# A change to a kernel

A Trainium2 kernel in raw Bass. Each change is traced through the code before it is run; then its result is given, and at the end why.

## The inputs

The reference program's inputs, by name, type and shape:

~~~text
x: float32 [4, 256, 256]
ctx_512: float32 [4, 256, 64]
L0_xattn_Wq: float32 [64, 64]
L0_xattn_Wk: float32 [64, 64]
L0_xattn_gamma_raw: float32 []
L0_ffn_router_w: float32 [8, 256]
L0_ffn_gate_w: float32 [8, 688, 256]
L0_ffn_up_w: float32 [8, 688, 256]
L0_ffn_down_w: float32 [8, 256, 688]
~~~

## The kernel

This version passes the check below. Parts that the changes do not touch are left out, as marked.

~~~python
import concourse.bass as bass
from concourse import mybir
from contextlib import ExitStack
F32 = mybir.dt.float32
F32R = mybir.dt.float32r
F16 = mybir.dt.float16
I32 = mybir.dt.int32
U32 = mybir.dt.uint32
ALU = mybir.AluOpType
ACT = mybir.ActivationFunctionType
AX = mybir.AxisListType
P = 128
B, N, D = 4, 256, 64
H = 256
TOK = B * N
NT = TOK // P
# ... lines 17 to 19 left out
E, F = 8, 688
KC = H // P
FCH = F // 2
FB = (F + P - 1) // P
FREST = F - (FB - 1) * P
GU_COLS = 2 * KC * F
W_COLS = GU_COLS + FB * H
MAXT = TOK // P
EPS = 1e-5
LOWEST = -3.4e38
SKIP = 4096.0
ROW = H + E
GU_PIECES = [(i * F, F) for i in range(2 * KC)]
D_PIECES = [(GU_COLS + i * (FB * H // 2), FB * H // 2) for i in range(2)]
PIECES = GU_PIECES + D_PIECES
POOL_PIECES = (3, 5)
DVE_PIECES = (0, 1, 2, 4)
SIM = [0, 1, 2, 3]
SUM, XNT, LOG, IDS = 4, 5, 6, 7
# ... lines 39 to 44 stand in the diff
        self.xg = [sb(f"xg{name}{i}", [P, ROW], F32) for i in range(gather_slots)]
        self.xt_hi = sb(f"xt_hi{name}", [P, KC, P], F32R)
        self.xt_lo = sb(f"xt_lo{name}", [P, KC, P], F32R)
        self.h = sb(f"h{name}", [P, FB * P], F32)
        self.y = sb(f"y{name}", [P, H], F32)
        self.from_rows = [sb(f"from_rows{name}{i}", [P, 1], U32) for i in range(gather_slots)]
        self.to_rows = sb(f"to_rows{name}", [P, 1], U32)
        self.gathered = [sem(f"gathered{name}{i}") for i in range(gather_slots)]
        self.from_listed = sem(f"from_listed{name}")
        self.to_listed = sem(f"to_listed{name}")
        self.x_transposed = sem(f"x_transposed{name}")
        self.x_hi_ready = sem(f"x_hi_ready{name}")
        self.x_ready = sem(f"x_ready{name}")
        self.gu_done = [sem(f"gu_done{name}{c}") for c in range(2)]
        self.silu_ready = [sem(f"silu_ready{name}{c}") for c in range(2)]
        self.h_ready = [sem(f"h_ready{name}{c}") for c in range(2)]
        self.h_transposed = [sem(f"h_transposed{name}{c}") for c in range(2)]
        self.ht_hi_ready = [sem(f"ht_hi_ready{name}{c}") for c in range(2)]
# ... lines 63 to 72 stand in the diff
    out_view = out.rearrange("b (r p) d -> p (b r) d", p=P)
    out_rows = out.rearrange("b n d -> (b n) d")
    scratch_view = scratch.rearrange("(j p) d -> p j d", p=P)
    ctx = ExitStack()
    with ctx:
        def sb(name, shape, dt):
            return ctx.enter_context(nc.sbuf_tensor(name, shape, dt))
        def sem(name):
            return ctx.enter_context(nc.semaphore(name))
        ps = ctx.enter_context(nc.psum_tensor("ps", [P, 8, 512], F32))
        xs = sb("xs", [P, NT, H], F32)
        x2 = sb("x2", [P, NT, H], F32)
        xn = sb("xn", [P, NT, ROW], F32)
        ctx_sb = sb("ctx_sb", [D, TOK], F32)
        wq_sb = sb("wq_sb", [D, D], F32)
        wk_sb = sb("wk_sb", [D, D], F32)
        qT = sb("qT", [D, TOK], F32)
        kT = sb("kT", [D, TOK], F32)
# ... lines 91 to 121 left out
        iota_hi = sb("iota_hi", [P, E * MAXT], F32)
        id1 = sb("id1", [P, NT], F32)
        lim = sb("lim", [P, MAXT], F32)
# ... lines 125 to 128 left out
        idxf = sb("idxf", [P, B, 2, TPB], F32)
        onehot = sb("onehot", [P, B, 2, TPB, E], F32)
        picked = sb("picked", [P, NT, E], F16)
        before = sb("before", [P, NT + 1, E], F16)
# ... lines 133 to 135 left out
        rank_i = sb("rank_i", [P, 2, TPB], I32)
        lo_i = sb("lo_i", [P, 2, TPB], I32)
        hi_i = sb("hi_i", [P, 2, TPB], I32)
        lo_f = sb("lo_f", [P, 2, TPB], F32)
        hi_f = sb("hi_f", [P, 2, TPB], F32)
        oh_lo = sb("oh_lo", [P, 2, TPB, P], F16)
        oh_hi = sb("oh_hi", [P, 2, TPB, E * MAXT], F16)
        id_hi = sb("id_hi", [P, 2, TPB, E * MAXT], F16)
        idm = sb("idm", [P, E * MAXT], F32)
        pad = sb("pad", [P, E * MAXT], F32)
        gather_ids = sb("gather_ids", [P, E * MAXT], U32)
        scatter_ids = sb("scatter_ids", [P, MAXT + E * MAXT], U32)
        counts = sb("counts", [P, E], F32)
        over = sb("over", [P, E, MAXT - 2], F32)
# ... lines 150 to 157 stand in the diff
        silu = [sb(f"silu{c}", [P, FCH], F32) for c in range(2)]
        ht_hi = sb("ht_hi", [P, FB, P], F32R)
        ht_lo = sb("ht_lo", [P, FB, P], F32R)
        A = TileClass("A", sb, sem, 2)
        Bc = TileClass("B", sb, sem, 2)
        C = TileClass("C", sb, sem, 1)
        x_loaded, ctx_loaded, small_loaded = sem("x_loaded"), sem("ctx_loaded"), sem("small_loaded")
        raw_loaded = [sem(f"raw_loaded{i}") for i in range(2)]
        w_hi_ready = [sem(f"w_hi_ready{i}") for i in range(2)]
        w_lo_gu = [sem(f"w_lo_gu{i}") for i in range(2)]
        w_lo_d = [sem(f"w_lo_d{i}") for i in range(2)]
        const_step, const_ready = sem("const_step"), sem("const_ready")
        cleared = sem("cleared")
        waits_passed = sem("waits_passed")
        proj_done, qk_ready = sem("proj_done"), sem("qk_ready")
        sim_done, sim_copied, sig_ready = sem("sim_done"), sem("sim_copied"), sem("sig_ready")
        gamma_ready, gamma_parts = sem("gamma_ready"), sem("gamma_parts")
        stats1_ready, ln1_ready, base_ready = sem("stats1_ready"), sem("ln1_ready"), sem("base_ready")
        pool_step, dve_step = sem("pool_step"), sem("dve_step")
        att_ready, sum_done, x2_ready = sem("att_ready"), sem("sum_done"), sem("x2_ready")
        stats2_ready, ln2_ready, xn_ready = sem("stats2_ready"), sem("ln2_ready"), sem("xn_ready")
        xnt_done, xnt_ready, logits_done = sem("xnt_done"), sem("xnt_ready"), sem("logits_done")
        diff_ready, prob_ready, row_ready = sem("diff_ready"), sem("prob_ready"), sem("row_ready")
# ... lines 181 to 186 stand in the diff
        def own_instruction(eng):
            eng.sem_inc(waits_passed, 1)
# ... lines 189 to 196 stand in the diff
                sp.dma_start(raw[slot][:, 0:KC * F], gate[e]).then_inc(raw_loaded[slot], 16)
                sp.dma_start(raw[slot][:, KC * F:GU_COLS], up[e]).then_inc(raw_loaded[slot], 16)
                sp.dma_start(raw[slot][:, GU_COLS:W_COLS - H], down[e]).then_inc(raw_loaded[slot], 16)
                sp.dma_start(raw[slot][0:FREST, W_COLS - H:W_COLS], down_rest[e]).then_inc(raw_loaded[slot], 16)
            sp.dma_start(ctx_sb[:], ctxT).then_inc(ctx_loaded, 16)
            sp.dma_start(wq_sb[:], wqT).then_inc(ctx_loaded, 16)
            sp.dma_start(wk_sb[:], wkT).then_inc(ctx_loaded, 16)
            sp.dma_start(xs[:], x_view).then_inc(x_loaded, 16)
            sp.dma_start(gam[:], gamma.partition_broadcast(P)).then_inc(small_loaded, 16)
            sp.dma_start(rw[:], routerT).then_inc(small_loaded, 16)
# ... lines 207 to 216 stand in the diff
                for s in range(2):
                    sp.wait_ge(w_lo_gu[s], 4 * q + 4)
                    sp.wait_ge(w_lo_d[s], 2 * q + 2)
                    e = 2 * q + s + 2
                    for dst, src in ((raw[s][:, 0:KC * F], gate), (raw[s][:, KC * F:GU_COLS], up),
                                     (raw[s][:, GU_COLS:W_COLS - H], down),
                                     (raw[s][0:FREST, W_COLS - H:W_COLS], down_rest)):
                        sp.dma_start(dst, src[bass.ds(e, 1)].rearrange("a p c -> p (a c)"))\
                          .then_inc(raw_loaded[s], 16)
        @block.tensor
        def _(pe):
# ... lines 228 to 233 left out
            for b in range(B):
# ... lines 235 to 240 left out
            for b in range(B):
                pe.wait_ge(att_ready, TPB * (b + 1))
                if b:
                    pe.wait_ge(x2_ready, b)
                for r in range(TPB):
                    o = ps[:, SUM, r * N:(r + 1) * N]
                    nc.tensor.matmul(o, ident[:], att[:, b * TPB + r, :], start=True, stop=False)
                    for c in range(TPB):
                        last = nc.tensor.matmul(ps[:, SUM, r * N + c * P:r * N + (c + 1) * P],
                                                att[:, b * TPB + c, r * P:(r + 1) * P], ident[:],
                                                start=False, stop=(c == TPB - 1))
                last.then_inc(sum_done, 1)
# ... lines 253 to 255 left out
                for r in range(TPB):
                    for k in range(KC):
                        last = nc.tensor.transpose(ps[:, XNT, (r * KC + k) * P:(r * KC + k + 1) * P],
                                                   xn[:, b * TPB + r, k * P:(k + 1) * P], ident[:])
                last.then_inc(xnt_done, 1)
# ... lines 261 to 263 left out
                for r in range(TPB):
                    for k in range(KC):
                        last = nc.tensor.matmul(ps[:, LOG, r * E:(r + 1) * E], xnT[:, r, k, :], rw[:, k, :],
                                                start=(k == 0), stop=(k == KC - 1))
                last.then_inc(logits_done, 1)
                pe.wait_ge(picked_ready, b + 1)
                j = slice(b * TPB, (b + 1) * TPB)
                o = ps[:, LOG, 64:64 + TPB * E]
                nc.tensor.matmul(o, earlier[:], picked[:, j, :].rearrange("p j e -> p (j e)"), start=True, stop=False)
                nc.tensor.matmul(o, ones_h[:], before[:, j, :].rearrange("p j e -> p (j e)"),
                                 start=False, stop=True).then_inc(rank_done, 1)
                if b == B - 1:
                    nc.tensor.matmul(ps[:, LOG, 128:128 + E], ones_h[:], before[:, NT, :],
                                     start=True, stop=True).then_inc(counts_done, 1)
                pe.wait_ge(ids_in_ready, b + 1)
                for c in range(2):
                    for r in range(TPB):
                        last = nc.tensor.matmul(ps[:, IDS, 0:E * MAXT], oh_lo[:, c, r, :], id_hi[:, c, r, :],
# ... lines 282 to 288 stand in the diff
                    last = nc.tensor.transpose(ps[:, XB, k * P:(k + 1) * P], t.xg[slot][:, k * P:(k + 1) * P], ident[:])
# ... lines 290 to 296 stand in the diff
                        hi_w, lo_w = w_hi[s][:, lo:lo + FCH], w_lo[s][:, lo:lo + FCH]
                        o = ps[:, bank, 0:FCH]
                        nc.tensor.matmul(o, t.xt_hi[:, k, :], hi_w, start=(k == 0), stop=False)
                        nc.tensor.matmul(o, t.xt_hi[:, k, :], lo_w, start=False, stop=False)
                        last = nc.tensor.matmul(o, t.xt_lo[:, k, :], hi_w, start=False, stop=(k == KC - 1))
# ... lines 302 to 308 stand in the diff
                    last.then_inc(t.h_transposed[i], 1)
            def down_product(t, n, s):
# ... lines 311 to 319 stand in the diff
                    nc.tensor.matmul(o, ht_hi[:, f, :], lo_w, start=False, stop=False)
                    last = nc.tensor.matmul(o, ht_lo[:, f, :], hi_w, start=False, stop=(f == FB - 1))
# ... lines 322 to 395 stand in the diff
            x_transpose(A, 0, 0, 1)
            with pe.Fori(0, E // 2 - 1) as q:
                expert(q, 0, False)
                expert(q, 1, False)
# ... lines 400 to 408 stand in the diff
            act.wait_ge(proj_done, 4)
            for half in range(2):
                nc.scalar.activation(qT[:, half * 512:(half + 1) * 512], ps[0:D, 4 + half, :], ACT.Copy,
                                     scale=1.0 / 16.0).then_inc(qk_ready, 1)
                nc.scalar.activation(kT[:, half * 512:(half + 1) * 512], ps[0:D, 6 + half, :], ACT.Copy)\
                  .then_inc(qk_ready, 1)
            for b in range(B):
                j = slice(b * TPB, (b + 1) * TPB)
                act.wait_ge(sim_done, TPB * (b + 1))
                nc.scalar.activation(sim[:, j, :], ps[:, SIM[b], :].rearrange("p (r n) -> p r n", r=TPB),
                                     ACT.Copy).then_inc(sim_copied, 1)
            act.wait_ge(small_loaded, 32)
            nc.scalar.activation(g_full[:], gam[:], ACT.Sigmoid).then_inc(gamma_ready, 1)
            for b in range(B):
# ... lines 423 to 432 left out
            for b in range(B):
                act.wait_ge(ln2_ready, b + 1)
                for r in range(TPB):
                    j = b * TPB + r
                    nc.scalar.activation(xn[:, j, 0:H], x2[:, j, :], ACT.Identity, scale=rstd2[:, j:j + 1],
                                         bias=nmr2[:, j:j + 1]).then_inc(xn_ready, 1)
                act.wait_ge(xnt_done, b + 1)
                if b:
                    act.wait_ge(logits_done, b)
                nc.scalar.activation(xnT[:], ps[:, XNT, :].rearrange("p (r k t) -> p r k t", r=TPB, k=KC), ACT.Copy)\
                  .then_inc(xnt_ready, 1)
                act.wait_ge(diff_ready, b + 1)
                js = slice(b * TPB, (b + 1) * TPB)
# ... lines 446 to 484 stand in the diff
                if s == 0:
                    with act.If(q > 0):
                        ht_high(Bc, e - 1)
                else:
                    ht_high(Bc, e - 1)
# ... lines 490 to 496 stand in the diff
                    gate_silu(C, n, 1)
                    if not last:
                        x_hi(A, e + 1)
                    gate_silu(Bc, e, 0)
                    ht_high(C, n)
                with act.Else():
                    ht_high(A, e)
                    if not last:
                        x_hi(A, e + 1)
                    gate_silu(Bc, e, 0)
# ... lines 507 to 513 stand in the diff
                expert(q, 1, False)
            expert(E // 2 - 1, 0, False)
            expert(E // 2 - 1, 1, True)
            ht_high(Bc, E - 1)
        @block.vector
        def _(dve):
            steps = [0]
            def step(ins):
                steps[0] += 1
                ins.then_inc(dve_step, 1)
# ... lines 524 to 526 left out
            for t in (A, Bc, C):
# ... lines 528 to 561 left out
            def residual(b):
# ... lines 563 to 566 left out
                nc.vector.scalar_tensor_tensor(x2[:, j, :], ps[:, SUM, :].rearrange("p (r n) -> p r n", r=TPB),
                                               g_half[:, 0:1], xs[:, j, :], ALU.mult, ALU.add).then_inc(x2_ready, 1)
                dve.wait_ge(x2_ready, b + 1)
                for r in range(TPB):
                    nc.vector.bn_stats(stats[:, b * TPB + r, :], x2[:, b * TPB + r, :]).then_inc(dve_step, 1)
# ... lines 572 to 575 left out
            def pick(b):
# ... lines 577 to 593 left out
                step(nc.vector.tensor_tensor(picked[:, j, :], onehot[:, b, 0], onehot[:, b, 1], ALU.add))
                for r in range(TPB):
                    t = b * TPB + r
                    ins = nc.vector.tensor_tensor(before[:, t + 1, :], before[:, t, :], picked[:, t, :], ALU.add)
# ... lines 598 to 605 left out
                nc.vector.tensor_tensor(xn[:, j, H:ROW], wsel[:, 0], wsel[:, 1], ALU.add).then_inc(row_ready, 1)
            def place(b):
# ... lines 608 to 614 left out
                step(nc.vector.tensor_reduce(rank[:], rsel[:], AX.X, ALU.add))
# ... lines 616 to 621 left out
                nc.vector.scalar_tensor_tensor(hi_f[:], idxf[:, b], float(MAXT), hi_i[:], ALU.mult, ALU.add)\
# ... lines 623 to 625 left out
                bl, bh = [P, 2, TPB, P], [P, 2, TPB, E * MAXT]
# ... lines 627 to 633 left out
            for b in range(B):
# ... lines 635 to 642 left out
            residual(B - 1)
            pick(B - 1)
            dve.wait_ge(counts_done, 1)
            step(nc.vector.tensor_copy(counts[:], ps[:, LOG, 128:128 + E]))
            bc = [P, E, MAXT - 2]
            step(nc.vector.tensor_tensor(over[:], counts[:, :, None].to_broadcast(bc),
                                         lim[:, None, 2:MAXT].to_broadcast(bc), ALU.is_gt))
            step(nc.vector.tensor_reduce(extra[:], over[:], AX.X, ALU.add))
            step(nc.vector.memset(extra_before[:, 0:1], 0.0))
            for e in range(1, E):
                step(nc.vector.tensor_tensor(extra_before[:, e:e + 1], extra_before[:, e - 1:e], extra[:, e - 1:e],
                                             ALU.add))
            step(nc.vector.tensor_scalar(extra_serial[:], extra[:], -1.0, 0.0, ALU.add, ALU.max))
# ... lines 656 to 662 stand in the diff
            nc.vector.tensor_scalar(pad[:], ps[:, IDS, 0:E * MAXT], 0.0, SKIP, ALU.is_equal, ALU.mult)\
              .then_inc(dve_step, 1)
            steps[0] += 2
# ... lines 666 to 698 stand in the diff
                    for i in pieces:
                        dve.wait_ge(w_hi_ready[1 - s], len(PIECES) * (q + s) + i + 1)
# ... lines 701 to 714 stand in the diff
                    with dve.If(q > 0):
                        ht_low(Bc, e - 1)
                else:
                    ht_low(Bc, e - 1)
                split_next(0)
                hidden(A, e, 1)
# ... lines 721 to 736 stand in the diff
                    hidden(Bc, e, 0)
# ... lines 738 to 744 stand in the diff
                    if not last:
# ... lines 746 to 754 stand in the diff
                expert(q, 1, False)
# ... lines 756 to 762 stand in the diff
            def step(ins):
                steps[0] += 1
                ins.then_inc(pool_step, 1)
                pool.wait_ge(pool_step, steps[0])
            nc.gpsimd.memset(ones_f[:], 1.0).then_inc(const_step, 1)
            nc.gpsimd.memset(ones_h[:], 1.0).then_inc(const_step, 1)
            nc.gpsimd.memset(minus_half[:], -0.5).then_inc(const_step, 1)
            pool.wait_ge(const_step, 3)
            nc.gpsimd.affine_select(out=ident[:], in_=ones_f[:], compare_op=ALU.is_equal, fill=0.0, base=0,
                                    pattern=[[-1, P]], channel_multiplier=1).then_inc(const_step, 1)
# ... lines 773 to 777 left out
            nc.gpsimd.iota(iota_hi[:], pattern=[[1, E * MAXT]], base=0, channel_multiplier=0, **imprecise)\
              .then_inc(const_step, 1)
            nc.gpsimd.iota(id1[:], pattern=[[P, NT]], base=1, channel_multiplier=1, **imprecise).then_inc(const_step, 1)
            nc.gpsimd.iota(lim[:], pattern=[[P, MAXT]], base=0, channel_multiplier=0, **imprecise).then_inc(const_step, 1)
            pool.wait_ge(const_step, 10)
            pool.sem_inc(const_ready, 1)
            pool.wait_ge(gamma_ready, 1)
            nc.gpsimd.tensor_scalar(g_half[:], g_full[:], 0.5, 0.0, ALU.mult, ALU.add).then_inc(gamma_parts, 1)
            nc.gpsimd.tensor_scalar(g_rest[:], g_full[:], -1.0, 1.0, ALU.mult, ALU.add).then_inc(gamma_parts, 1)
            nc.gpsimd.tensor_scalar(g_neg[:], g_full[:], 1.0, -1.0, ALU.mult, ALU.add).then_inc(gamma_parts, 1)
            pool.wait_ge(stats1_ready, NT)
            pool.wait_ge(gamma_parts, 3)
            step(nc.gpsimd.tensor_scalar(ve[:], mv1[:, :, 1], 1.0, EPS, ALU.mult, ALU.add))
            step(nc.gpsimd.tensor_tensor(rstd[:], ve[:], minus_half[:], ALU.pow))
            nc.gpsimd.tensor_scalar(ln_scale[:], rstd[:], g_rest[:, 0:1], 1.0, ALU.mult, ALU.add).then_inc(ln1_ready, 1)
            step(nc.gpsimd.tensor_tensor(lnb[:], rstd[:], mv1[:, :, 0], ALU.mult))
            nc.gpsimd.tensor_scalar(ln_bias[:], lnb[:], g_neg[:, 0:1], 0.0, ALU.mult, ALU.add).then_inc(ln1_ready, 1)
            def split_lo(slot, uses, i):
                pool.wait_ge(w_hi_ready[slot], len(PIECES) * uses + i + 1)
                nc.gpsimd.tensor_tensor(piece(w_lo[slot], i), piece(raw[slot], i), piece(w_hi[slot], i).bitcast(F32),
                                        ALU.subtract).then_inc((w_lo_gu if i < len(GU_PIECES) else w_lo_d)[slot], 1)
            for b in range(B):
                j = slice(b * TPB, (b + 1) * TPB)
                pool.wait_ge(stats2_ready, TPB * (b + 1))
                step(nc.gpsimd.tensor_scalar(ve2[:, j], mv2[:, j, 1], 1.0, EPS, ALU.mult, ALU.add))
# ... lines 803 to 808 stand in the diff
            def gather(t, n, e, tile, slot):
# ... lines 810 to 894 stand in the diff
    from concourse import mybir as my
    from concourse.bass_utils import run_bass_kernel_spmd as run
    a = {k: np.asarray(v) for k, v in inputs.items()}
    e, f, h = a["L0_ffn_gate_w"].shape
    kc = h // 128
    whole = f // 128 * 128
    down_t = a["L0_ffn_down_w"].transpose(0, 2, 1)
    def contraction_first(w):
        return w.reshape(e, f, kc, 128).transpose(0, 3, 2, 1).reshape(e, 128, kc * f)
    laid_out = {
# ... lines 905 to 924 left out
~~~

## The check

Each version is built for the chip and then run in the instruction-level simulator with its race detector on. The run must end, and the outputs must be finite and agree with the reference within bounds. A version can fail by a data race, a semaphore race, a deadlock, NaN or inf, wrong values, a read of memory that it has not written, or a refusal by the build. The simulator fills memory that was never written with NaN and refuses most reads of bytes that still belong to an earlier tile.

## Change 1, to the kernel above

~~~diff
--- before.py
+++ after.py
@@ -39,6 +39,8 @@
 GB, UB = [0, 2], [1, 3]
 TB = [4, 6]
 XB, YB = 5, 7
+def after(tiles):
+    return tiles + 1
 class TileClass:
     def __init__(self, name, sb, sem, gather_slots):
         self.name = name
@@ -63,10 +65,11 @@
         self.ht_ready = [sem(f"ht_ready{name}{c}") for c in range(2)]
         self.down_done = sem(f"down_done{name}")
         self.y_ready = sem(f"y_ready{name}")
-        self.scattered = [sem(f"scattered{name}{i}") for i in range(gather_slots)]
-    def wait_scattered_before(self, eng, q, s, back=0):
-        slot, tiles = {-1: (s, q + 1), 0: (1 - s, q + s), 1: (s, q)}[back]
-        eng.wait_ge(self.scattered[slot], 16 * tiles)
+    def start_counts(self, eng):
+        for s in (self.from_listed, self.to_listed, self.x_transposed, self.x_hi_ready, self.x_ready, *self.gu_done,
+                  *self.silu_ready, *self.h_ready, *self.h_transposed, *self.ht_hi_ready, *self.ht_ready,
+                  self.down_done, self.y_ready):
+            eng.sem_inc(s, 1)
 def xattn_moe_kernel(nc, x, ctxT, wqT, wkT, gamma, routerT, gate, up, down, down_rest, out):
     scratch = nc.dram_tensor("xn_rows", (TOK, ROW), F32, kind="Internal").ap()
     x_view = x.rearrange("b (r p) d -> p (b r) d", p=P)
@@ -150,8 +153,8 @@
         extra = sb("extra", [P, E], F32)
         extra_serial = sb("extra_serial", [P, E], F32)
         extra_before = sb("extra_before", [P, E], F32)
-        ctl = sb("ctl", [P, 4, E], I32)
-        EXTRA, SO_FAR, SERIAL, PIPED = range(4)
+        ctl = sb("ctl", [P, 3, E], I32)
+        EXTRA, SO_FAR, SERIAL = range(3)
         raw = [sb(f"raw{i}", [P, W_COLS], F32) for i in range(2)]
         w_hi = [sb(f"w_hi{i}", [P, W_COLS], F32R) for i in range(2)]
         w_lo = [sb(f"w_lo{i}", [P, W_COLS], F32R) for i in range(2)]
@@ -181,6 +184,7 @@
         picked_ready, rank_done, ids_in_ready = sem("picked_ready"), sem("rank_done"), sem("ids_in_ready")
         ids_done, counts_done, lists_ready = sem("ids_done"), sem("counts_done"), sem("lists_ready")
         x2_stored, rows_stored = sem("x2_stored"), sem("rows_stored")
+        landed = sem("landed")
         block = ctx.enter_context(nc.Block())
         def piece(w, i):
             return w[:, PIECES[i][0]:PIECES[i][0] + PIECES[i][1]]
@@ -189,8 +193,7 @@
         def load_control(eng, e):
             at = slice(e, e + 1) if isinstance(e, int) else bass.ds(e, 1)
             return [eng.value_load(ctl[0:1, row, at], min_val=0, max_val=top)
-                    for row, top in ((EXTRA, MAXT - 2), (SO_FAR, 2 * TOK // P), (SERIAL, MAXT - 3),
-                                     (PIPED, 2 * TOK // P))]
+                    for row, top in ((EXTRA, MAXT - 2), (SO_FAR, 2 * TOK // P), (SERIAL, MAXT - 3))]
         @block.sync
         def _(sp):
             def load_expert(e, slot):
@@ -207,10 +210,13 @@
             sp.wait_ge(cleared, 2)
             load_expert(0, 0)
             load_expert(1, 1)
+            for t in (A, Bc, C):
+                t.start_counts(sp)
             for b in range(B):
                 j = slice(b * TPB, (b + 1) * TPB)
-                sp.wait_ge(x2_ready, b + 1)
-                sp.dma_start(out_view[:, j, :], x2[:, j, :]).then_inc(x2_stored, 16)
+                if b < B - 1:
+                    sp.wait_ge(x2_ready, b + 1)
+                    sp.dma_start(out_view[:, j, :], x2[:, j, :]).then_inc(x2_stored, 16)
                 sp.wait_ge(row_ready, b + 1)
                 sp.dma_start(scratch_view[:, j, :], xn[:, j, :]).then_inc(rows_stored, 16)
             with sp.Fori(0, E // 2 - 1) as q:
@@ -282,7 +288,7 @@
                                                 start=(b == 0 and c == 0 and r == 0),
                                                 stop=(b == B - 1 and c == 1 and r == TPB - 1))
                 last.then_inc(ids_done, 1)
-            pe.wait_ge(lists_ready, 6)
+            pe.wait_ge(lists_ready, 5)
             def x_transpose(t, n, slot, gathers):
                 pe.wait_ge(t.gathered[slot], 16 * gathers)
                 for k in range(KC):
@@ -290,7 +296,7 @@
                 last.then_inc(t.x_transposed, 1)
             def gate_up(t, n, c, s):
                 if c == 0:
-                    pe.wait_ge(t.x_ready, n + 1)
+                    pe.wait_ge(t.x_ready, after(n + 1))
                 for bank, m in ((GB[c], 0), (UB[c], 1)):
                     for k in range(KC):
                         lo = (m * KC + k) * F + c * FCH
@@ -302,7 +308,7 @@
                 last.then_inc(t.gu_done[c], 1)
             def h_transpose(t, n):
                 for i, blocks in enumerate((range(0, 4), range(4, FB))):
-                    pe.wait_ge(t.h_ready[1 - i], n + 1)
+                    pe.wait_ge(t.h_ready[1 - i], after(n + 1))
                     for f in blocks:
                         last = nc.tensor.transpose(ps[:, TB[i], (f % 4) * P:(f % 4 + 1) * P],
                                                    t.h[:, f * P:(f + 1) * P], ident[:])
@@ -311,9 +317,9 @@
                 o = ps[:, YB, 0:H]
                 for f in range(FB):
                     if f == 0:
-                        pe.wait_ge(t.ht_ready[0], n + 1)
+                        pe.wait_ge(t.ht_ready[0], after(n + 1))
                     if f == 4:
-                        pe.wait_ge(t.ht_ready[1], n + 1)
+                        pe.wait_ge(t.ht_ready[1], after(n + 1))
                     lo = GU_COLS + f * H
                     hi_w, lo_w = w_hi[s][:, lo:lo + H], w_lo[s][:, lo:lo + H]
                     nc.tensor.matmul(o, ht_hi[:, f, :], hi_w, start=(f == 0), stop=False)
@@ -322,74 +328,73 @@
                 last.then_inc(t.down_done, 1)
             def expert(q, s, last):
                 e = 2 * q + s
-                extras, so_far, serial, piped = load_control(pe, e)
+                extras, so_far, serial = load_control(pe, e)
                 pe.wait_ge(w_lo_gu[s], 4 * q + 4)
                 def previous_b_transpose():
                     h_transpose(Bc, e - 1)
-                def previous_b_down(c_count):
-                    pe.wait_ge(A.y_ready, e)
-                    pe.wait_ge(C.y_ready, c_count)
+                def previous_b_down():
+                    pe.wait_ge(A.y_ready, after(e))
+                    pe.wait_ge(C.y_ready, after(so_far))
                     down_product(Bc, e - 1, 1 - s)
-                with pe.If(serial > 0):
-                    pe.wait_ge(A.x_ready, e + 1)
-                    pe.wait_ge(Bc.h_ready[0], e)
-                    pe.wait_ge(Bc.h_ready[1], e)
-                    pe.wait_ge(A.y_ready, e)
-                    pe.wait_ge(w_lo_d[s], 2 * q + 2)
-                    own_instruction(pe)
-                    with pe.Fori(0, serial) as t:
-                        n = so_far + t
-                        pe.wait_ge(C.y_ready, n)
-                        x_transpose(C, n, 0, n + 1)
-                        gate_up(C, n, 0, s)
-                        gate_up(C, n, 1, s)
-                        h_transpose(C, n)
-                        down_product(C, n, s)
-                pe.wait_ge(A.x_ready, e + 1)
+                pe.wait_ge(A.x_ready, after(e + 1))
                 x_transpose(Bc, e, s, q + 1)
-                pe.wait_ge(Bc.h_ready[0], e)
+                pe.wait_ge(Bc.h_ready[0], after(e))
                 gate_up(A, e, 0, s)
                 if s == 0:
                     with pe.If(q > 0):
                         previous_b_transpose()
                 else:
                     previous_b_transpose()
-                pe.wait_ge(Bc.h_ready[1], e)
+                pe.wait_ge(Bc.h_ready[1], after(e))
                 gate_up(A, e, 1, s)
-                def b_down(c_count):
+                def b_down():
                     if s == 0:
                         with pe.If(q > 0):
-                            previous_b_down(c_count)
+                            previous_b_down()
                     else:
-                        previous_b_down(c_count)
+                        previous_b_down()
                 def next_a():
                     if not last:
-                        pe.wait_ge(Bc.x_ready, e + 1)
+                        pe.wait_ge(Bc.x_ready, after(e + 1))
                         x_transpose(A, e + 1, 1 - s, q + 1 + s)
                 with pe.If(extras > 0):
-                    n = piped
-                    pe.wait_ge(Bc.x_ready, e + 1)
+                    n = so_far
+                    pe.wait_ge(Bc.x_ready, after(e + 1))
                     x_transpose(C, n, 0, n + 1)
-                    b_down(n)
+                    b_down()
                     h_transpose(A, e)
                     gate_up(C, n, 0, s)
-                    pe.wait_ge(Bc.y_ready, e)
+                    pe.wait_ge(Bc.y_ready, after(e))
                     pe.wait_ge(w_lo_d[s], 2 * q + 2)
                     down_product(A, e, s)
                     gate_up(C, n, 1, s)
                     next_a()
-                    pe.wait_ge(C.h_ready[0], n + 1)
+                    pe.wait_ge(C.h_ready[0], after(n + 1))
                     gate_up(Bc, e, 0, s)
                     h_transpose(C, n)
                     gate_up(Bc, e, 1, s)
-                    pe.wait_ge(A.y_ready, e + 1)
+                    pe.wait_ge(A.y_ready, after(e + 1))
                     down_product(C, n, s)
+                    if not last:
+                        pe.wait_ge(A.x_ready, after(e + 2))
+                    with pe.If(serial > 0):
+                        pe.wait_ge(Bc.h_ready[0], after(e + 1))
+                        pe.wait_ge(Bc.h_ready[1], after(e + 1))
+                        own_instruction(pe)
+                        with pe.Fori(0, serial) as t:
+                            n = so_far + 1 + t
+                            pe.wait_ge(C.y_ready, after(n))
+                            x_transpose(C, n, 0, n + 1)
+                            gate_up(C, n, 0, s)
+                            gate_up(C, n, 1, s)
+                            h_transpose(C, n)
+                            down_product(C, n, s)
                 with pe.Else():
-                    b_down(so_far)
+                    b_down()
                     h_transpose(A, e)
                     next_a()
                     gate_up(Bc, e, 0, s)
-                    pe.wait_ge(Bc.y_ready, e)
+                    pe.wait_ge(Bc.y_ready, after(e))
                     pe.wait_ge(w_lo_d[s], 2 * q + 2)
                     down_product(A, e, s)
                     gate_up(Bc, e, 1, s)
@@ -400,9 +405,9 @@
             expert(E // 2 - 1, 0, False)
             expert(E // 2 - 1, 1, True)
             h_transpose(Bc, E - 1)
-            extras, so_far, _, _ = load_control(pe, E - 1)
-            pe.wait_ge(A.y_ready, E)
-            pe.wait_ge(C.y_ready, so_far + extras)
+            extras, so_far, _ = load_control(pe, E - 1)
+            pe.wait_ge(A.y_ready, after(E))
+            pe.wait_ge(C.y_ready, after(so_far + extras))
             down_product(Bc, E - 1, 1)
         @block.scalar
         def _(act):
@@ -446,39 +451,34 @@
                 nc.scalar.activation(prob[:, 0, js], diff[:, js], ACT.Sigmoid).then_inc(prob_ready, 1)
                 nc.scalar.activation(prob[:, 1, js], diff[:, js], ACT.Sigmoid, scale=-1.0).then_inc(prob_ready, 1)
             def x_hi(t, n):
-                act.wait_ge(t.x_transposed, n + 1)
+                act.wait_ge(t.x_transposed, after(n + 1))
                 nc.scalar.activation(t.xt_hi[:], ps[:, XB, 0:H].rearrange("p (k t) -> p k t", k=KC), ACT.Copy)\
                   .then_inc(t.x_hi_ready, 1)
             def gate_silu(t, n, c):
-                act.wait_ge(t.gu_done[c], n + 1)
+                act.wait_ge(t.gu_done[c], after(n + 1))
                 nc.scalar.activation(silu[c][:], ps[:, GB[c], 0:FCH], ACT.Silu).then_inc(t.silu_ready[c], 1)
             def ht_high(t, n):
                 for i, (f0, f1) in enumerate(((0, 4), (4, FB))):
-                    act.wait_ge(t.h_transposed[i], n + 1)
+                    act.wait_ge(t.h_transposed[i], after(n + 1))
                     nc.scalar.activation(ht_hi[:, f0:f1, :],
                                          ps[:, TB[i], 0:(f1 - f0) * P].rearrange("p (f t) -> p f t", t=P),
                                          ACT.Copy).then_inc(t.ht_hi_ready[i], 1)
             def expert(q, s, last):
                 e = 2 * q + s
-                extras, so_far, serial, piped = load_control(act, e)
+                extras, so_far, serial = load_control(act, e)
                 def split_next(*pieces):
                     if last:
                         return
                     for i in pieces:
                         if i == 0:
                             act.wait_ge(raw_loaded[1 - s], 64 * (q + s + 1))
-                            act.wait_ge(Bc.gu_done[1], e)
+                            act.wait_ge(Bc.gu_done[1], after(e))
+                            act.wait_ge(C.gu_done[1], after(so_far))
                         if i == len(GU_PIECES):
-                            act.wait_ge(Bc.down_done, e)
+                            act.wait_ge(Bc.down_done, after(e))
+                            act.wait_ge(C.down_done, after(so_far))
                         nc.scalar.activation(piece(w_hi[1 - s], i), piece(raw[1 - s], i), ACT.Copy)\
                           .then_inc(w_hi_ready[1 - s], 1)
-                with act.If(serial > 0):
-                    with act.Fori(0, serial) as t:
-                        n = so_far + t
-                        x_hi(C, n)
-                        gate_silu(C, n, 0)
-                        gate_silu(C, n, 1)
-                        ht_high(C, n)
                 x_hi(Bc, e)
                 split_next(0)
                 gate_silu(A, e, 0)
@@ -490,7 +490,7 @@
                 split_next(1)
                 gate_silu(A, e, 1)
                 with act.If(extras > 0):
-                    n = piped
+                    n = so_far
                     x_hi(C, n)
                     ht_high(A, e)
                     gate_silu(C, n, 0)
@@ -507,7 +507,14 @@
                 split_next(2, 3)
                 gate_silu(Bc, e, 1)
                 split_next(4, 5)
-            act.wait_ge(lists_ready, 6)
+                with act.If(serial > 0):
+                    with act.Fori(0, serial) as t:
+                        n = so_far + 1 + t
+                        x_hi(C, n)
+                        gate_silu(C, n, 0)
+                        gate_silu(C, n, 1)
+                        ht_high(C, n)
+            act.wait_ge(lists_ready, 5)
             x_hi(A, 0)
             with act.Fori(0, E // 2 - 1) as q:
                 expert(q, 0, False)
@@ -656,7 +663,6 @@
             nc.vector.tensor_copy(ctl[:, EXTRA, :], extra[:]).then_inc(lists_ready, 1)
             nc.vector.tensor_copy(ctl[:, SO_FAR, :], extra_before[:]).then_inc(lists_ready, 1)
             nc.vector.tensor_copy(ctl[:, SERIAL, :], extra_serial[:]).then_inc(lists_ready, 1)
-            nc.vector.tensor_tensor(ctl[:, PIPED, :], extra_before[:], extra_serial[:], ALU.add).then_inc(lists_ready, 1)
             place(B - 1)
             dve.wait_ge(ids_done, B)
             nc.vector.tensor_scalar(idm[:], ps[:, IDS, 0:E * MAXT], -1.0, 0.0, ALU.add, ALU.max).then_inc(dve_step, 1)
@@ -666,33 +672,30 @@
             dve.wait_ge(dve_step, steps[0])
             nc.vector.tensor_copy(gather_ids[:], idm[:]).then_inc(lists_ready, 1)
             nc.vector.tensor_tensor(scatter_ids[:, MAXT:], idm[:], pad[:], ALU.add).then_inc(lists_ready, 1)
-            dve.wait_ge(lists_ready, 6)
+            dve.wait_ge(lists_ready, 5)
             def x_lo(t, n):
-                dve.wait_ge(t.x_hi_ready, n + 1)
+                dve.wait_ge(t.x_hi_ready, after(n + 1))
                 nc.vector.tensor_tensor(t.xt_lo[:], ps[:, XB, 0:H].rearrange("p (k t) -> p k t", k=KC),
                                         t.xt_hi[:].bitcast(F32), ALU.subtract).then_inc(t.x_ready, 1)
             def hidden(t, n, c):
-                dve.wait_ge(t.silu_ready[c], n + 1)
-                dve.wait_ge(t.h_transposed[1], n)
+                dve.wait_ge(t.silu_ready[c], after(n + 1))
+                dve.wait_ge(t.h_transposed[1], after(n))
                 nc.vector.tensor_tensor(t.h[:, c * FCH:(c + 1) * FCH], silu[c][:], ps[:, UB[c], 0:FCH],
                                         ALU.mult).then_inc(t.h_ready[c], 1)
             def ht_low(t, n):
                 for i, (f0, f1) in enumerate(((0, 4), (4, FB))):
-                    dve.wait_ge(t.ht_hi_ready[i], n + 1)
+                    dve.wait_ge(t.ht_hi_ready[i], after(n + 1))
                     nc.vector.tensor_tensor(ht_lo[:, f0:f1, :],
                                             ps[:, TB[i], 0:(f1 - f0) * P].rearrange("p (f t) -> p f t", t=P),
                                             ht_hi[:, f0:f1, :].bitcast(F32), ALU.subtract).then_inc(t.ht_ready[i], 1)
-            def weigh(t, n, slot, e, q, s, back=0):
-                dve.wait_ge(t.down_done, n + 1)
-                if t is C:
-                    dve.wait_ge(C.scattered[0], 16 * n)
-                else:
-                    t.wait_scattered_before(dve, q, s, back)
+            def weigh(t, n, slot, e):
+                dve.wait_ge(t.down_done, after(n + 1))
+                dve.wait_ge(t.to_listed, after(n + 1))
                 nc.vector.tensor_scalar(t.y[:], ps[:, YB, 0:H], t.xg[slot][:, bass.ds(H + e, 1)], None,
                                         ALU.mult).then_inc(t.y_ready, 1)
             def expert(q, s, last):
                 e = 2 * q + s
-                extras, so_far, serial, piped = load_control(dve, e)
+                extras, so_far, serial = load_control(dve, e)
                 def split_next(*pieces):
                     if last:
                         return
@@ -701,14 +704,6 @@
                         nc.vector.tensor_tensor(piece(w_lo[1 - s], i), piece(raw[1 - s], i),
                                                 piece(w_hi[1 - s], i).bitcast(F32), ALU.subtract)\
                           .then_inc((w_lo_gu if i < len(GU_PIECES) else w_lo_d)[1 - s], 1)
-                with dve.If(serial > 0):
-                    with dve.Fori(0, serial) as t:
-                        n = so_far + t
-                        x_lo(C, n)
-                        hidden(C, n, 0)
-                        hidden(C, n, 1)
-                        ht_low(C, n)
-                        weigh(C, n, 0, e, q, s)
                 x_lo(Bc, e)
                 hidden(A, e, 0)
                 if s == 0:
@@ -721,16 +716,16 @@
                 def weigh_b():
                     if s == 0:
                         with dve.If(q > 0):
-                            weigh(Bc, e - 1, 1 - s, e - 1, q, s, back=1)
+                            weigh(Bc, e - 1, 1 - s, e - 1)
                     else:
-                        weigh(Bc, e - 1, 1 - s, e - 1, q, s, back=1)
+                        weigh(Bc, e - 1, 1 - s, e - 1)
                 with dve.If(extras > 0):
-                    n = piped
+                    n = so_far
                     x_lo(C, n)
                     weigh_b()
                     ht_low(A, e)
                     hidden(C, n, 0)
-                    weigh(A, e, s, e, q, s)
+                    weigh(A, e, s, e)
                     hidden(C, n, 1)
                     if not last:
                         x_lo(A, e + 1)
@@ -738,7 +733,7 @@
                     ht_low(C, n)
                     split_next(1)
                     hidden(Bc, e, 1)
-                    weigh(C, n, 0, e, q, s)
+                    weigh(C, n, 0, e)
                 with dve.Else():
                     weigh_b()
                     ht_low(A, e)
@@ -746,9 +741,17 @@
                         x_lo(A, e + 1)
                     split_next(1)
                     hidden(Bc, e, 0)
-                    weigh(A, e, s, e, q, s)
+                    weigh(A, e, s, e)
                     hidden(Bc, e, 1)
                 split_next(2, 4)
+                with dve.If(serial > 0):
+                    with dve.Fori(0, serial) as t:
+                        n = so_far + 1 + t
+                        x_lo(C, n)
+                        hidden(C, n, 0)
+                        hidden(C, n, 1)
+                        ht_low(C, n)
+                        weigh(C, n, 0, e)
             x_lo(A, 0)
             with dve.Fori(0, E // 2 - 1) as q:
                 expert(q, 0, False)
@@ -756,7 +759,7 @@
             expert(E // 2 - 1, 0, False)
             expert(E // 2 - 1, 1, True)
             ht_low(Bc, E - 1)
-            weigh(Bc, E - 1, 1, E - 1, E // 2 - 1, 1)
+            weigh(Bc, E - 1, 1, E - 1)
         @block.gpsimd
         def _(pool):
             steps = [0]
@@ -803,6 +806,8 @@
                 step(nc.gpsimd.tensor_tensor(rstd2[:, j], ve2[:, j], minus_half[:, j], ALU.pow))
                 step(nc.gpsimd.tensor_tensor(nm2[:, j], rstd2[:, j], mv2[:, j, 0], ALU.mult))
                 nc.gpsimd.tensor_scalar(nmr2[:, j], nm2[:, j], -1.0, 0.0, ALU.mult, ALU.add).then_inc(ln2_ready, 1)
+                if b == B - 1:
+                    pool.dma_start(out_view[:, j, :], x2[:, j, :]).then_inc(landed, 16)
                 if b < B - 1:
                     split_lo(0, 0, 2 * b)
                     split_lo(0, 0, 2 * b + 1)
@@ -810,85 +815,67 @@
                 own_instruction(pool)
                 nc.gpsimd.tensor_copy(t.from_rows[slot][:], gather_ids[:, bass.ds(e * MAXT + tile, 1)])\
                   .then_inc(t.from_listed, 1)
-                pool.wait_ge(t.from_listed, n + 1)
+                pool.wait_ge(t.from_listed, after(n + 1))
                 own_instruction(pool)
                 pool.indirect_dma_start(out=t.xg[slot][:], out_offset=None, in_=scratch,
                                         in_offset=bass.IndirectOffsetOnAxis(ap=t.from_rows[slot][:], axis=0))\
                     .then_inc(t.gathered[slot], 16)
-            def scatter(t, n, e, tile, slot):
+            def scatter(t, n, e, tile, scatters_before):
+                pool.wait_ge(landed, 16 * (scatters_before + 1))
                 own_instruction(pool)
                 nc.gpsimd.tensor_copy(t.to_rows[:], scatter_ids[:, bass.ds((e + 1) * MAXT + tile, 1)])\
                   .then_inc(t.to_listed, 1)
-                pool.wait_ge(t.to_listed, n + 1)
-                pool.wait_ge(t.y_ready, n + 1)
+                pool.wait_ge(t.to_listed, after(n + 1))
+                pool.wait_ge(t.y_ready, after(n + 1))
                 own_instruction(pool)
                 pool.indirect_dma_start(out=out_rows, in_=t.y[:], in_offset=None,
                                         out_offset=bass.IndirectOffsetOnAxis(ap=t.to_rows[:], axis=0),
                                         bounds_check=TOK - 1, oob_is_err=False, compute_op=ALU.add)\
-                    .then_inc(t.scattered[slot], 16)
-            pool.wait_ge(lists_ready, 6)
+                    .then_inc(landed, 16)
+            pool.wait_ge(lists_ready, 5)
             pool.wait_ge(rows_stored, 16 * B)
             gather(A, 0, 0, 0, 0)
             gather(Bc, 0, 0, 1, 0)
-            pool.wait_ge(x2_stored, 16 * B)
+            pool.wait_ge(x2_stored, 16 * (B - 1))
+            pool.wait_ge(landed, 16)
             def expert(q, s, last):
                 e = 2 * q + s
-                extras, so_far, serial, piped = load_control(pool, e)
-                with pool.If(serial > 0):
-                    A.wait_scattered_before(pool, q, s)
-                    own_instruction(pool)
-                    with pool.Fori(0, serial) as t:
-                        n = so_far + t
-                        pool.wait_ge(C.scattered[0], 16 * n)
-                        gather(C, n, e, 3 + t, 0)
-                        scatter(C, n, e, 3 + t, 0)
+                extras, so_far, serial = load_control(pool, e)
                 with pool.If(extras > 0):
-                    pool.wait_ge(C.y_ready, piped)
-                    gather(C, piped, e, 2, 0)
+                    pool.wait_ge(C.y_ready, after(so_far))
+                    gather(C, so_far, e, 2, 0)
                 if not last:
                     gather(A, e + 1, e + 1, 0, 1 - s)
                     split_lo(1 - s, q + s, 3)
                 def previous_b():
-                    A.wait_scattered_before(pool, q, s)
-                    Bc.wait_scattered_before(pool, q, s, back=1)
-                    pool.wait_ge(C.scattered[0], 16 * before_b)
-                    scatter(Bc, e - 1, e - 1, 1, 1 - s)
-                with pool.If(extras > 0):
-                    before_b = piped
-                    if s == 0:
-                        with pool.If(q > 0):
-                            previous_b()
-                    else:
+                    scatter(Bc, e - 1, e - 1, 1, 2 * e - 1 + so_far)
+                if s == 0:
+                    with pool.If(q > 0):
                         previous_b()
-                with pool.Else():
-                    before_b = so_far
-                    if s == 0:
-                        with pool.If(q > 0):
-                            previous_b()
-                    else:
-                        previous_b()
+                else:
+                    previous_b()
                 if not last:
                     gather(Bc, e + 1, e + 1, 1, 1 - s)
-                Bc.wait_scattered_before(pool, q, s)
-                A.wait_scattered_before(pool, q, s)
-                scatter(A, e, e, 0, s)
+                scatter(A, e, e, 0, 2 * e + so_far)
                 with pool.If(extras > 0):
-                    A.wait_scattered_before(pool, q, s, back=-1)
-                    pool.wait_ge(C.scattered[0], 16 * piped)
-                    scatter(C, piped, e, 2, 0)
+                    scatter(C, so_far, e, 2, 2 * e + 1 + so_far)
                 if not last:
                     split_lo(1 - s, q + s, 5)
+                with pool.If(serial > 0):
+                    with pool.Fori(0, serial) as t:
+                        n = so_far + 1 + t
+                        pool.wait_ge(C.y_ready, after(n))
+                        gather(C, n, e, 3 + t, 0)
+                        scatter(C, n, e, 3 + t, 2 * e + 1 + n)
             with pool.Fori(0, E // 2 - 1) as q:
                 expert(q, 0, False)
                 expert(q, 1, False)
             expert(E // 2 - 1, 0, False)
             expert(E // 2 - 1, 1, True)
-            extras, so_far, _, _ = load_control(pool, E - 1)
-            A.wait_scattered_before(pool, E // 2 - 1, 1, back=-1)
-            Bc.wait_scattered_before(pool, E // 2 - 1, 1)
-            pool.wait_ge(C.scattered[0], 16 * (so_far + extras))
-            scatter(Bc, E - 1, E - 1, 1, 1)
-            Bc.wait_scattered_before(pool, E // 2 - 1, 1, back=-1)
+            extras, so_far, _ = load_control(pool, E - 1)
+            scatter(Bc, E - 1, E - 1, 1, 2 * E - 1 + so_far + extras)
+            pool.wait_ge(landed, 16 * (2 * E + so_far + extras + 1))
+            own_instruction(pool)
 def kernel(**inputs):
     import numpy as np
     import concourse.bacc as bacc
~~~

### Trace

1. Hunks in order.
 - `after(tiles)` returns tiles + 1.
 - `scattered` and `wait_scattered_before` go; `start_counts` adds 1 to each non-gather semaphore of a class.
 - `ctl` shrinks to three rows, PIPED gone, and `load_control` returns three values.
 - `landed` is new.
 - SP runs `start_counts` for A, Bc, C and no longer stores x2 for b = 3.
 - `lists_ready` waits drop from 6 to 5.
 - PE, ACT and DVE: waits are shifted by one, and the serial C loop moves from the head of each expert to its end, after the pipelined C tile.
 - ACT `split_next` gains waits on `C.gu_done[1]` and `C.down_done`.
 - DVE `weigh` waits on `t.to_listed` in place of `scattered`.
 - Pool stores x2 for b = 3, and every scatter waits on one chain, `landed`.

2. Names and counts. `lists_ready` is incremented for EXTRA, SO_FAR, SERIAL, gather_ids and scatter_ids: five, equal to the new wait. No printed line still uses `piped` or `PIPED`. Removing one row of `ctl` leaves indices 0 to 2, which fit [P, 3, E].

3. Can the start increment be confused with a tile's increment? SP executes `t.start_counts(sp)` before it issues any `rows_stored` DMA. Pool passes `pool.wait_ge(rows_stored, 16 * B)` before the first gather, and x_transposed, x_ready, gu_done and the rest all follow from a gather. So the start value precedes every tile increment. `pe.wait_ge(Bc.h_ready[0], after(e))` at e = 0 asks for 1 and is met by SP alone. That closes it.

4. Do the `landed` constants agree? The Pool x2 store gives 16.
 - Scatter A of e = 0 has argument 0 and waits for 16.
 - With so_far = 0 and no extras, e = 1 scatters Bc(0) with 2·1−1 = 1, waiting for 32 (store plus A(0)), then A(1) with 2, waiting for 48.
 - With an extra at e, C has 2e+1+so_far, after e+1 A tiles, e Bc tiles and so_far C tiles. Serial n has 2e+1+n.
 - The tail Bc(7) has 15+so_far+extras, and the final wait is 16·(17+so_far+extras).
 All agree, and every scatter waits for the whole total before it, so no partial DMA count is misread. The Trainium skill's DMA page warns that two DMAs in flight on one semaphore can satisfy a wait early; here only one is in flight at a time.

5. Is the Pool store of x2 for b = 3 ordered? It comes after `pool.wait_ge(stats2_ready, TPB * (b + 1))`; the bn_stats it rests on come after `dve.wait_ge(x2_ready, b + 1)`. Pool then waits `landed` ≥ 16 and `x2_stored` ≥ 48 before any scatter adds into `out`. The rows are written before the first accumulate.

6. Now `weigh`. The line `dve.wait_ge(t.to_listed, after(n + 1))` makes DVE depend on Pool having entered the matching scatter. For Bc tile e−1 it needs to_listed ≥ e+1: the start 1 plus e Bc scatters. The e-th is `scatter(Bc, e - 1, e - 1, 1, ...)`, issued by Pool within expert e. What stands in front of it on Pool? With extras > 0, `pool.wait_ge(C.y_ready, after(so_far))` and the C gather; then in either case `gather(A, e + 1, ...)`, then `split_lo(1 - s, q + s, 3)`, then `previous_b()`. split_lo waits `w_hi_ready[slot]` ≥ 6·uses+4, that is, ACT's piece 3.

7. Where does ACT produce piece 3? In `split_next(2, 3)`, after the whole If/Else on extras. Take the Else branch first, e = 1. ACT needs ht_high(A,1), x_hi(A,2) and gate_silu(Bc,1,0). PE in Else runs b_down, h_transpose(A,1), next_a, gate_up(Bc,1,0), and only then `pe.wait_ge(Bc.y_ready, after(e))`. b_down waits A.y_ready and C.y_ready of earlier tiles; h_transpose(A) needs both hidden(A,1,·), which DVE issues before weigh_b. So ACT reaches piece 3 without weigh_b, Pool goes on, to_listed rises, and weigh_b runs. No cycle here.

8. The If branch, extras > 0, e = 1 (q = 0, s = 1), so_far = 0, n = 0. ACT order: x_hi(C,0), ht_high(A,1), gate_silu(C,0,0), gate_silu(C,0,1), x_hi(A,2), gate_silu(Bc,1,0), ht_high(C,0), then split_next(2,3). So piece 3 needs gate_silu(C,0,1), which waits `C.gu_done[1]` ≥ 2.

9. PE order there: x_transpose(C,0), b_down, h_transpose(A,1), gate_up(C,0,0), `pe.wait_ge(Bc.y_ready, after(e))`, the w_lo_d wait, down_product(A,1), and only then gate_up(C,0,1). The Bc.y_ready wait asks for 2: the start 1 plus weigh(Bc,0). Hence gate_up(C,0,1) waits for weigh(Bc,0).

10. Does the chain shut? weigh(Bc,0) waits Bc.to_listed ≥ 2. Bc.to_listed is 1 until Pool enters scatter(Bc,0). Pool stands at split_lo(0, 1, 3), waiting w_hi_ready[0] ≥ 10. ACT has given 6 for expert 0 plus pieces 0 and 1, at most 8. ACT stands at gate_silu(C,0,1), PE at Bc.y_ready, DVE at weigh_b. PE, DVE, Pool and ACT each wait on the next: a cycle. No other line increments these semaphores for these tiles. In the removed code weigh waited only for earlier scatters, so this edge is new.

11. When does the branch occur? `over` compares counts with lim from index 2, 256 upward, so extras > 0 needs an expert with more than 256 assigned tokens. `picked` sums two onehots per token, so 1024 tokens give 2048 assignments over 8 experts, a mean of exactly 256. Unless routing is exactly even, or only experts 0 and 7 overflow, some e from 1 to 6 meets it. Expert 0 escapes because its Bc.y_ready wait is 1; expert 7 escapes because `last` skips split_lo. The inputs are not printed, but an overflow among 1 to 6 is very likely.

12. Other places, briefly. The serial loop at the end: PE waits Bc.h_ready and A.x_ready before using the XB and gate banks, and ACT's new `C.gu_done[1]` and `C.down_done` waits at after(so_far) protect weights still read by the last serial tile. `to_rows` is rewritten only after all earlier scatters landed. `C.xg[0]` is rewritten only after `C.y_ready`. None of these shows a fault.

13. Forecast: a hang at the first expert from 1 to 6 with more than 256 tokens, through weigh → to_listed → split_lo piece 3 → gate_silu(C,1) → gate_up(C,1) → Bc.y_ready → weigh. It holds on every schedule once that branch is taken, and no race or build refusal was found ahead of it.

Verdict before the run: it deadlocks (chance of passing: 5 in 100).

### Result

The version deadlocked.

~~~text
DeadlockException: Deadlock detected!
simulate(): machine quiescent with 7 timeline(s) still parked — deadlock:
  Core 0: ACT waits for PE, PE waits for DVE, DVE waits for PL, PL waits for ACT.
  The program has branches, so an instruction said to be still to come may never run.
  Core 0: ACT is stuck at I-2285 (Activation, kernel.py:459): gu_doneC1 (Sem149) is 1 and must be >= 2. PE I-521 (Matmult, kernel.py:307) adds 1 on each pass of its loop, and PE is stuck in that loop at I-894; 7 more instructions would add to it.
  Core 0: PE is stuck at I-894 (EventSemaphore, just before kernel.py:325): y_readyB (Sem141) is 1 and must be >= 2. DVE I-3244 (TensorScalarPtr, kernel.py:694) adds 1 on each pass of its loop, and DVE is stuck in that loop at I-4921; 8 more instructions would add to it.
  Core 0: DVE is stuck at I-4921 (FusedRegOps, just before kernel.py:694): to_listedB (Sem124) is 1 and must be >= 2. PL I-4088 (TensorCopy, kernel.py:826) adds 1 on each pass of its loop, and PL is stuck in that loop at I-4319; 4 more instructions would add to it.
  Core 0: PL is stuck at I-4319 (TensorTensor, kernel.py:800): w_hi_ready0 (Sem167) is 8 and must be >= 10. ACT I-2262 (Activation, kernel.py:480) adds 1 on each pass of its loop, and ACT is stuck in that loop at I-2285; 5 more instructions would add to it.
  Core 0: SP is stuck at I-4836 (FusedRegOps, just before kernel.py:230): w_lo_gu0 (Sem169) is 5 and must be >= 8. PL I-4319 (TensorTensor, kernel.py:800) would add 1, but PL is stuck at it; 4 more instructions would add to it.
~~~

## Trying a fix

Step 10 found this cycle at e = 1: ACT at gu_doneC1, PE at y_readyB, DVE at to_listedB, Pool at w_hi_ready0, 8 against 10. Pool must enter both scatters before awaiting piece 3, because weigh(A, e) also precedes hidden(C, n, 1), which ht_high(C, n) and piece 3 need, even at e = 0.

~~~diff
--- before.py
+++ after.py
@@ -847,5 +847,4 @@
                 if not last:
                     gather(A, e + 1, e + 1, 0, 1 - s)
-                    split_lo(1 - s, q + s, 3)
                 def previous_b():
                     scatter(Bc, e - 1, e - 1, 1, 2 * e - 1 + so_far)
@@ -861,4 +860,5 @@
                     scatter(C, so_far, e, 2, 2 * e + 1 + so_far)
                 if not last:
+                    split_lo(1 - s, q + s, 3)
                     split_lo(1 - s, q + s, 5)
                 with pool.If(serial > 0):
~~~

Within an expert Pool now raises to_listed for the previous Bc, for A and for the pipelined C tile before it waits for any weight piece, so each of these weighs can finish. Within an expert no compute engine needs w_lo piece 3; PE asks for it only afterwards, SP's wait for it holds only the load for a later expert, and the counts per expert stay the same. ACT gives pieces 3 and 5 without weigh(C), and before its serial loop. The remaining risk is a fault in the moved serial loop or in left-out lines that the hang hid. Chance of passing: 86 in 100.

The patched version passed the check.

The pass confirms that the ring at expert 1 is gone: the patch cures the fault with the chain on `landed` and the `to_listed` waits kept. Pool gives up splitting piece 3 while those scatters are pending, and places it even behind C's scatter, which the second ring does not ask for. Expert 0 had no C tile, so the cause's "even at e = 0" rests on the code alone. No chip run was made.

## Why change 1 failed

The rule comes from the code and the message: each engine passes its waits in program order, so an increment is held by every wait ahead of it.

The earlier passing kernel also had `split_lo` ahead of `previous_b`. There, of Pool's work, `weigh` waited only on earlier scatters, so Pool's wait did not hold DVE.

A chip would hang too: the Trainium skill's page on debugging hangs lists unsatisfiable semaphore waits as a cause.

The trace in hindsight. The forecast of a deadlock was right. Steps 6 to 10 decided it.

Step 11 is false in "Expert 0 escapes because its Bc.y_ready wait is 1". With extras at expert 0, Pool waits at piece 3 (w_hi_ready[1] ≥ 4) before `scatter(A, e, e, 0, ...)`. DVE's `weigh(A, e, s, e)` then waits for A's to_listed ≥ 2 and precedes `hidden(C, n, 1)`. PE's `h_transpose(C, n)` needs that, ACT's `ht_high(C, n)` needs the transpose, and piece 3 follows it.

That is a second ring. It would also catch experts 1 to 6 if only Bc's scatter were moved ahead of the split, so the patched version puts A's scatter ahead as well; no run tested that part alone. Step 13's "first expert from 1 to 6" should be 0 to 6.

The result settles step 11's doubt about the inputs: expert 1 overflowed, and expert 0 did not, since C's gu_done[1] still held its start value.

To carry over. When a change makes a consumer wait on a semaphore that another engine raises inside a later task, list every wait standing ahead of that increment on the raising engine, and follow each in both branches and at the first trip, including waits for unrelated work such as weight splitting.
